# A change to a kernel

A Trainium2 kernel in raw Bass. Each change is traced through the code before it is run; then its result is given, and at the end why.

## The inputs

From the reference program:

~~~python
kernel_name = 'mk_seq_postln_d1_jaxref_r8_e10f01'
~~~

The reference program's inputs, by name, type and shape:

~~~text
L0_attn_x: float32 [8, 512, 128]
L0_attn_Wq: float32 [128, 128]
L0_attn_bq: float32 [128]
L0_attn_Wk: float32 [128, 128]
L0_attn_bk: float32 [128]
L0_attn_Wv: float32 [128, 128]
L0_attn_bv: float32 [128]
L0_attn_Wo: float32 [128, 128]
L0_attn_bo: float32 [128]
L0_attn_phase_modulators: float32 [16, 16]
L0_attn_interference_weights: float32 [16]
L0_ffn_index_b: int32 [256]
L0_ffn_index_t: int32 [256]
L0_ffn_sw1: float32 [64, 128]
L0_ffn_sb1: float32 [64]
L0_ffn_sw2: float32 [64, 128]
L0_ffn_sb2: float32 [64]
L0_ffn_sw3: float32 [128, 64]
L0_ffn_sb3: float32 [128]
L0_ffn_s_ln_g: float32 [64]
L0_ffn_s_ln_b: float32 [64]
L0_ffn_sg_w: float32 [1, 128]
L0_ffn_sg_b: float32 [1]
L0_ffn_eg_w: float32 [8, 128]
L0_ffn_eg_b: float32 [8]
L0_ffn_exp_bias: float32 [8]
L0_ffn_ew1: float32 [8, 64, 128]
L0_ffn_eb1: float32 [8, 64]
L0_ffn_ew2: float32 [8, 64, 128]
L0_ffn_eb2: float32 [8, 64]
L0_ffn_ew3: float32 [8, 128, 64]
L0_ffn_eb3: float32 [8, 128]
L0_ffn_sel_ln_g: float32 [64]
L0_ffn_sel_ln_b: float32 [64]
~~~

## The kernel

This version passes the check below. Parts that the changes do not touch are left out, as marked.

~~~python
from contextlib import ExitStack
import numpy as np
import concourse.bass as bass
from concourse import mybir
ALU = mybir.AluOpType
ACT = mybir.ActivationFunctionType
AX = mybir.AxisListType
F32 = mybir.dt.float32
F32R = mybir.dt.float32r
I32 = mybir.dt.int32
I16 = mybir.dt.int16
BF16 = mybir.dt.bfloat16
P = 128
B, S, E = 8, 512, 128
H, D = 16, 8
W = 16
HID = 64
EXPERTS = 8
M = 256
NB = 4
NG = B // NB
T = S // P
GT = NB * T
NT = B * T
UNITS = NG * H
L = 32
SCALE = float(1.0 / np.sqrt(D))
EPS = 1e-5
MAGIC = float(1.5 * 2 ** 23)
TWO_PI_PARTS = (6.28125, 0.0019350051879882812, 3.019916050561733e-07)
RSQRT_MAGIC = float(0x5f3759df)
NEWTON_STEPS = 3
SLOTS = 3
W_GROUPS = [(0, 3), (3, 3), (6, 3), (9, 3), (12, 3), (15, 1)]
WA = W - 1
X_COLS = NB * S
SHARED_B = 2
ACT_LAST = T * X_COLS - (NB - SHARED_B) * S
PIECES = T + 1
LOG2_E = float(np.log2(np.e))
LOWEST_Y = -126.0
EXP2_A, EXP2_B, EXP2_C, EXP2_D = 5.5933580, 42.364143, 197.45122, 12068.066
EXP2_ONE = 12068.069
PIECE_OPS = 7
PIECE_LINKS = 5
PIECE_STEPS = {0: (0, 3), 1: (3, 5), 2: (5, 6), 3: (6, 8), 4: (8, 10), 5: (10, 12), 6: (12, 15), 7: (15, 18), 8: (18, 19),
               9: (19, 21), 10: (21, 22), 11: (22, 24), 12: (24, 27), 13: (27, 31), 14: (31, 35)}
PRODUCT_STEPS = {5: 0, 7: 1, 10: 2, 14: 3, WA + 1: 4}
COPY_STEPS = {2: 0, 5: 1, 8: 2, 11: 3, 14: 4, WA + 1: 5}
TURN_STEPS = {4: 0, 7: 1, 10: 2, 13: 3, WA: 4, WA + 2: 5}
LAST_PIECE_STEPS = {0: (0, 3), 1: (3, 5), 2: (5, 7), 3: (7, 10), 4: (10, 12), 5: (12, 15), 6: (15, 18), 7: (18, 20),
                    8: (20, 23), 9: (23, 26), 10: (26, 28), 11: (28, 31), 12: (31, 35)}
LAST_PRODUCT_STEPS = {4: 0, 7: 1, 9: 2, 12: 3, 14: 4}
LAST_COPY_STEPS = {2: 0, 5: 1, 8: 2, 11: 3, 13: 4, 14: 5}
LAST_TURN_STEPS = {4: 0, 7: 1, 10: 2, 13: 3, 14: 4, WA: 5}
NWG = len(W_GROUPS)
GROUP_AT = [0, 1, 2, 3, 5, 4]
FIRST_OF = {w0: g for g, (w0, n) in enumerate(W_GROUPS)}
LAST_OF = {w0 + n - 1: g for g, (w0, n) in enumerate(W_GROUPS)}
SLOT_OF = {w: w - w0 for w0, n in W_GROUPS for w in range(w0, w0 + n)}
def steps_of(u, usual, last):
    return last if u == UNITS - 1 else usual
def due(u, w, usual, last):
    now = [(v, steps_of(v, usual, last).get(w + (u - v) * WA)) for v in (u - 1, u) if 0 <= v < UNITS]
    return [(v, what) for v, what in now if what is not None]
R_M = D
R_AUG = D + 1
A = D + 1
VPAD = (SLOTS - 1) * A
LOOP_TILES, LOOP_CHUNKS = 2, GT // 2
TAIL_TILES, TAIL_CHUNKS = 4, GT // 4
HALF = TAIL_CHUNKS // 2
KERR = 2.7e-18 * 1e6
COS_ONE = 2.0 ** -12 / KERR * 0.99
B_LINKS = 5
FFW_LOADS = 15
E_LOADS = 16 * 11
ALL_STORED = 16 * (1 + LOOP_CHUNKS + 2)
MOE_DONE = 6
FF_STEPS = {12: 1, 13: 2, 14: 2.5, 15: 3, 16: 4, 23: 5, 24: 5.5, 25: 5.7, 27: 6, 28: 7, 29: 7.5}
NORMS = 3
EXPERTS_STEP = 8
FF_EXP_STEP = 19
def postln_kernel(nc, a):
    with ExitStack() as ctx:
        def sb(name, shape, dt=F32):
            return ctx.enter_context(nc.sbuf_tensor(name, shape, dt))
        def sem(name):
            return ctx.enter_context(nc.semaphore(name))
        x_group = sb("x_group", [P, NB * S])
        comb = sb("comb", [P, NT, E])
        s_t = sb("s_t", [P, 2, T * NB * S])
# ... lines 93 to 109 left out
        ln_one = sb("ln_one", [P, 1])
        ident = sb("ident", [P, P])
        w_qkv = sb("w_qkv", [P, 3, E])
        b_qkv = sb("b_qkv", [P, 3, H])
# ... lines 114 to 128 left out
        class Chunk:
            WIDTHS = (E, E, E, E, E, HID, HID, 6, 1, 1, 1, 1, 1)
            def __init__(self, k, buffers):
                self.k, self.buffers = k, buffers
                (self.xr, self.xb, self.tt, self.y, self.x1, self.u, self.e,
                 self.stats, self.mean, self.var, self.rstd, self.nt, self.shift) = buffers
                self.h, self.x1b = self.xr, self.y
            def part(self, t0, k):
                return Chunk(k, [b[:, t0:t0 + k, :] for b in self.buffers])
        def new_chunk(k, take):
            return Chunk(k, [take(k * n).rearrange("p (k n) -> p k n", k=k) for n in Chunk.WIDTHS])
# ... lines 140 to 142 left out
        def from_loop_memory(n):
            loop_taken[0] += n
            return loop_memory[:, loop_taken[0] - n:loop_taken[0]]
        loop_chunk = new_chunk(LOOP_TILES, from_loop_memory)
        comb_chunk = loop_chunk.tt
        x_bo = x_group[:].rearrange("p (k e) -> p k e", e=E)
        flat_probs = probs[:].rearrange("p a n -> p (a n)")
        flat_s = s_t[:].rearrange("p a n -> p (a n)")
        taken = [0]
        def scratch(n):
            taken[0] += n
            return flat_s[:, taken[0] - n:taken[0]]
        MT = M // P
        EC = EXPERTS * HID // P
        tail_taken = [0]
        def from_tail_memory(n):
            if tail_taken[0] + n > 2 * T * NB * S:
                return scratch(n)
            tail_taken[0] += n
            return flat_probs[:, tail_taken[0] - n:tail_taken[0]]
# ... lines 163 to 168 left out
        G = 1 + EXPERTS
# ... lines 170 to 198 left out
        psum = ctx.enter_context(nc.psum_tensor("psum", [P, 8, S], F32))
# ... lines 200 to 203 left out
        def products_of(v, wg):
            return psum[:, 7, :] if wg == NWG - 1 else o_ps[(v * (NWG - 1) + wg) % 2]
        names = ("x_loaded_0 x_loaded_1 x_loaded_2 x_loaded_3 x2_loaded w_staged ffw_copied ffw_shifted qk_projected w_summed_copied sw3_zeroed w_loaded ffw_loaded pm_loaded xg_loaded masks_zeroed b_loaded masks_ready xn_stored "
# ... lines 207 to 211 left out
                 "qa_ready st_done st_copied exp_done pv_done o_copied ot_done rz_done norm_done sum_done comb_done chain "
                 "ffw_turned ffw_ready xr_loaded bo_loaded bo_added xb_done residual_done xb_ready cs_ready x1_ready x1_stored y2_ready out_stored "
                 "ff_pe1 ff_pe2 ff_pe3 ff_pe4 ff_pe6 ff_pe7 ff_dve1 ff_dve3 ff_dve4 ff_dve5 ff_dve6 ff_exp "
                 "x1b_ready stats_ready rstd_chain rstd_ready ln_ready x1_act tt_act piece_ready piece_used piece_chain u_act y2_act").split()
# ... lines 216 to 219 left out
        def on_all(ap, n):
            return ap.rearrange("(o n) -> o n", o=1).broadcast_to([P, n])
        def chunk_of(c):
            return tail.part(c * TAIL_TILES, TAIL_TILES), LOOP_CHUNKS + c, GT + c * TAIL_TILES
        def tail_bank(stage, c):
            if stage == 6:
                bank = (0, 1, 3, 0)[c]
                return psum[:, bank, c // 3 * (S // 2):(c // 3 + 1) * (S // 2)]
            return psum[:, (0 if stage in (1, 3) else 4) + c, :]
        def one_way(eng):
            eng.wait_ge(s["flag_ready"], 1)
            return eng.value_load(flag[0:1, 0:1], min_val=0, max_val=1)
        class Linked:
            def __init__(self, dve, chain, base):
                self.dve, self.chain, self.base, self.n = dve, chain, base, 0
            def __call__(self, ins, fill=None, at=0):
                self.n += 1
                ins.then_inc(self.chain, 1)
                if fill is not None:
                    fill(at)
                self.dve.wait_ge(self.chain, self.base + self.n)
        C_WAVE = 12
        C_TILE = W * C_WAVE
        C_UNIT = T * C_TILE
        def cos_pe(pe):
            with pe.Fori(0, UNITS) as u:
# ... lines 246 to 248 left out
                for i in range(3):
                    for b in range(NB):
                        last = nc.tensor.matmul(prep[L * b:L * b + L, i, :], w_head[:, 0, i, :],
                                                x_group[:, b * S:(b + 1) * S], start=True, stop=True)
                last.then_inc(s["c_proj"], 1)
                pe.wait_ge(s["c_qkv"], u + 1)
                for qt in range(T):
                    last = nc.tensor.transpose(prep[:, 3, qt * P:(qt + 1) * P], v_t[:, qt * P:(qt + 1) * P], ident[:])
                last.then_inc(s["c_vturned"], 1)
                pe.wait_ge(s["c_v"], u + 1)
                for qt in range(T):
                    n1 = u * T + (qt + 1)
                    for b in range(NB):
                        last = nc.tensor.matmul(prep[:, b, :], q_t[L * b:L * b + D, qt * P:(qt + 1) * P],
                                                k_t[L * b:L * b + D, :], start=True, stop=True)
                    last.then_inc(s["c_scores"], 1)
                    pe.wait_ge(s["c_sum"], n1)
                    for b in range(NB):
                        for kt in range(T):
                            last = nc.tensor.transpose(psum[:, 4 + b, kt * P:(kt + 1) * P],
                                                       wave[4][:, b, kt * P:(kt + 1) * P], ident[:])
                    last.then_inc(s["c_turned"], 1)
                    pe.wait_ge(s["c_copied"], n1)
# ... lines 272 to 277 left out
        def cos_act(act):
            with act.Fori(0, UNITS) as u:
                for qt in range(T):
                    with act.Fori(0, W) as w:
                        t1 = (u * T + qt) * W + w + 1
                        act.wait_ge(s["c_angle"], t1)
                        nc.scalar.activation(wave[2], wave[1], ACT.Sin, bias=half_pi[:, 0:1], scale=-1.0).then_inc(s["c_cos"], 1)
                        act.wait_ge(s["c_max"], t1)
                        for b in range(NB):
                            last = nc.scalar.activation(wave[3][:, b, :], wave[2][:, b, :], ACT.Exp, bias=cos_small[:, 0, b:b + 1],
                                                        accum_out=cos_small[:, 1, b:b + 1])
                        last.then_inc(s["c_exp"], 1)
        def cos_dve(dve):
            with dve.Fori(0, UNITS) as u:
# ... lines 292 to 298 left out
                for qt in range(T):
# ... lines 300 to 303 left out
                    with dve.Fori(0, W) as w:
# ... lines 305 to 318 left out
                        link(nc.vector.tensor_tensor(wave[2], wave[2], wave[0], ALU.mult))
                        nc.vector.tensor_reduce(cos_small[:, 0, :], wave[2], AX.X, ALU.max, negate=True).then_inc(s["c_max"], 1)
                        dve.wait_ge(s["c_exp"], t1)
                        link(nc.vector.reciprocal(cos_small[:, 2, :], cos_small[:, 1, :]))
# ... lines 323 to 342 left out
        def _(sp):
# ... lines 344 to 346 left out
            for i, name in enumerate(("L0_ffn_index_b", "L0_ffn_index_t")):
                sp.dma_start(index[:, i, :], a[name].rearrange("(j p) -> p j", p=P), allow_slow_non_contiguous=True) \
                    .then_inc(s["i_loaded"], 16)
            sp.wait_ge(s["sw3_zeroed"], 1)
# ... lines 351 to 356 left out
            for half in range(2):
                for i, name in enumerate(("L0_ffn_s_ln_g", "L0_ffn_s_ln_b")):
                    sp.dma_start(ln_col[half * HID:(half + 1) * HID, i:i + 1], a[name].rearrange("(h o) -> h o", o=1),
                                 allow_slow_non_contiguous=True).then_inc(s["ffw_loaded"], 16)
            sp.wait_ge(s["x_copied"], NT // 4)
            sp.dma_start(a["x_next"], x_next).then_inc(s["xn_stored"], 16)
            sp.wait_ge(s["xn_stored"], 16)
            fast = one_way(sp)
            with sp.If(fast == 1):
                sp.wait_ge(s["proj_done"], H)
                sp.dma_start(x_group[:], a["x_next"]).then_inc(s["xg_loaded"], 16)
            with sp.Else():
                sp.wait_ge(s["c_proj"], H)
                sp.dma_start(x_group[:], a["x_next"]).then_inc(s["xg_loaded"], 16)
            with sp.Fori(0, LOOP_CHUNKS - 1) as k:
                tile = bass.ds(k * LOOP_TILES, LOOP_TILES)
# ... lines 373 to 410 left out
        def _(pool):
            nc.gpsimd.memset(ident[:], 0.0).then_inc(s["masks_zeroed"], 1)
            nc.gpsimd.memset(minus_half[:], -0.5)
            nc.gpsimd.memset(quarter[:], 0.25)
            nc.gpsimd.memset(one_row[:], 1.0)
            nc.gpsimd.memset(w_head[:], 0.0).then_inc(s["masks_zeroed"], 1)
            pool.wait_ge(s["masks_zeroed"], 2)
            nc.gpsimd.affine_select(out=ident[:], in_=ident[:], compare_op=ALU.not_equal, fill=1.0, base=0,
                                    pattern=[[-1, P]], channel_multiplier=1).then_inc(s["masks_ready"], 1)
            def stage(n, p, done=s["staged"]):
                h = n % H
                nc.gpsimd.tensor_copy(w_head[:, p, :, 0:D], w_qkv[:, :, bass.ds(h * D, D)])
                if done is s["c_staged"]:
                    nc.gpsimd.tensor_copy(c2_head[:, p, :], c2[:, :, bass.ds(h, 1)])
                nc.gpsimd.tensor_copy(b_head[:, p, :], b_qkv[:, :, bass.ds(h, 1)]).then_inc(done, 1)
# ... lines 426 to 443 left out
            def add_rows(ch, k, loaded):
                pool.wait_ge(s["xr_loaded"], loaded)
                nc.gpsimd.tensor_tensor(ch.xb, ch.xr, rows[:, BO:BO + 1, :].broadcast_to([P, ch.k, E]), ALU.add) \
                    .then_inc(s["xb_ready"], 1)
            def add_sb3(ch, k):
                pool.wait_ge(s["x1_ready"], k + 1)
                nc.gpsimd.tensor_tensor(ch.x1b, ch.x1, rows[:, SB3:SB3 + 1, :].broadcast_to([P, ch.k, E]), ALU.add) \
                    .then_inc(s["x1b_ready"], 1)
# ... lines 452 to 459 left out
            with pool.If(fast == 1):
# ... lines 461 to 480 left out
                with pool.Fori(H // 2, H - 1) as i:
                    pair_of_units(1, i)
                pair_of_units(1, H - 1, last=True)
            with pool.Else():
                pool.wait_ge(s["st_copied"], T)
# ... lines 486 to 550 left out
            def exp_of_h(ch, k):
                act.wait_ge(s["ff_dve4"], k + 1)
                nc.scalar.activation(ch.e, ch.h[:, :, 0:HID], ACT.Exp, scale=-1.0).then_inc(s["ff_exp"], 1)
# ... lines 554 to 577 left out
            def copy_tile(stage, c, done, n=TAIL_TILES):
                ch, k, t0 = chunk_of(c)
                act.wait_ge(s[f"ff_pe{stage}"], k + 1)
                nc.scalar.activation(ch.tt[:, 0:n, :].rearrange("p k e -> p (k e)"), tail_bank(stage, c)[:, 0:n * E], ACT.Copy) \
                    .then_inc(s[done], 1)
            def scale_tiles(src, dst, chunks, done):
                for c in chunks:
                    for j in range(c * TAIL_TILES, (c + 1) * TAIL_TILES):
                        last = nc.scalar.activation(dst[:, j, :], src[:, j, :], ACT.Identity, bias=tail.shift[:, j, :],
                                                    scale=tail.rstd[:, j, :])
                    last.then_inc(s[done], 1)
# ... lines 589 to 648 left out
        def piece_pe(pe, n, u):
            pe.wait_ge(s["piece_ready"], u * PIECES + (n + 2))
            if n == 0:
                pe.wait_ge(s["o_copied"], max(u * NWG + 1, 2))
            wg, kt = (NWG - 1, n) if n < T else (LAST_OF[WA - 1], T - 1)
            c0 = VPAD if n < T else VPAD - A * SLOT_OF[WA - 1]
            for b in range(NB) if n < T else range(SHARED_B, NB):
                at = b * S if n < T else (b - SHARED_B) * S
                last = nc.tensor.matmul(products_of(u, wg)[L * b:L * b + SLOTS * A, :],
                                        v_pad[:, u % 2, b * T + kt, c0:c0 + SLOTS * A],
                                        x_p[:, at:at + S], start=(n == 0), stop=(n == T - 1 or (n == T and u < UNITS - 1)))
            last.then_inc(s["piece_used"], 1)
        def turn_x(pe, g, b, bank):
            for j in range(T):
                last = nc.tensor.transpose(psum[:, bank, j * P:(j + 1) * P], x_rows[:, g * GT + b * T + j, :], ident[:])
            last.then_inc(s["x_turned"], 1)
        def prep_pe(pe, step, n, p, group, first=False):
            def banks(j):
                return psum[:, 4:8, :] if first and j % 2 else prep
            if step == 1:
# ... lines 669 to 673 left out
                for i in range(3):
                    for b in range(NB):
                        if first and i == 0:
                            pe.wait_ge(s["x_copied"], b + 1)
                        last = nc.tensor.matmul(psum[L * b:L * b + L, 5 if first and i == 2 else i, :], w_head[:, p, i, :],
                                                x_group[:, b * S:(b + 1) * S], start=True, stop=True)
                    if first and i == 1:
                        last.then_inc(s["qk_projected"], 1)
                last.then_inc(s["proj_done"], 1)
                if first:
                    pe.wait_ge(s["ones_ready"], 1)
                    nc.tensor.matmul(psum[:, 7, 0:2 * E], ones, w_sq, start=True, stop=True).then_inc(s["w_summed"], 1)
            if 2 <= step < 2 + T:
                qt = step - 2
# ... lines 688 to 693 left out
                for b in range(NB):
                    last = nc.tensor.matmul(banks(qt)[:, b, :], q_t[L * b:L * b + D, qt * P:(qt + 1) * P],
                                            k_t[L * b:L * b + D, :], start=True, stop=True)
                last.then_inc(s["scores_done"], 1)
            if step == 2 + T:
                pe.wait_ge(s["max_done"], n * T + T - int(first))
                for qt in range(T):
                    nc.tensor.transpose(prep[:, 1, qt * P:(qt + 1) * P], v_t[:, qt * P:(qt + 1) * P], ident[:])
                if first:
                    pe.wait_ge(s["x2_loaded"], 16)
                    for b in range(2):
                        turn_x(pe, 1, b, 2 + b)
                    pe.wait_ge(s["max_done"], T)
                for qt in range(T):
                    last = nc.tensor.transpose(prep[:, 0, qt * P:(qt + 1) * P], m_pad[:, qt, :], ident[:])
                last.then_inc(s["mrow_done"], 1)
                if first:
                    for b in range(2, NB):
                        turn_x(pe, 1, b, 2 + b)
                    pe.wait_ge(s["ffw_loaded"], 16 * FFW_LOADS)
                    nc.tensor.transpose(psum[:, 6, 0:P], sw12, ident[:])
                    nc.tensor.transpose(psum[:, 6, P:2 * P], sw3[:, 0, :, :].rearrange("p a h -> p (a h)"), ident[:])
                    nc.tensor.transpose(psum[:, 6, 2 * P:3 * P], sw3[:, 1, :, :].rearrange("p a h -> p (a h)"), ident[:]) \
                        .then_inc(s["ffw_turned"], 1)
                    pe.wait_ge(s["ffw_copied"], 1)
                    nc.tensor.matmul(psum[:, 6, 3 * P:4 * P], ln_col[:, 1:2].broadcast_to([P, P]), sw3_t[:, 0, :],
                                     start=True, stop=True).then_inc(s["ffw_shifted"], 1)
            if 4 + T <= step < 4 + 2 * T:
                kt = step - 4 - T
                if kt == 0:
                    pe.wait_ge(s["qa_ready"], n + 1)
                    if first:
                        pe.wait_ge(s["x_copied"], NB + 2)
                elif first and kt == 1:
                    pe.wait_ge(s["x_copied"], 2 * NB)
                    pe.wait_ge(s["ffw_ready"], 1)
                elif first:
                    pe.wait_ge(s["st_copied"], kt - 1)
                else:
                    pe.wait_ge(s["st_copied"], n * T + kt)
                for b in range(NB):
                    last = nc.tensor.matmul(banks(kt)[:, b, :], k_t[L * b:L * b + R_AUG, kt * P:(kt + 1) * P],
                                            q_t[L * b:L * b + R_AUG, :], start=True, stop=True)
                last.then_inc(s["st_done"], 1)
        def prep_dve(dve, step, n, p, first=False):
            def banks(j):
                return psum[:, 4:8, :] if first and j % 2 else prep
            if step == 1 and first:
                dve.wait_ge(s["staged"], 1)
                dve.wait_ge(s["qk_projected"], 1)
                nc.vector.tensor_scalar(q_t[:], prep[:, 0, :], b_head[:, p, 0:1], SCALE, ALU.add, ALU.mult)
                nc.vector.tensor_scalar(k_t[:], prep[:, 1, :], b_head[:, p, 1:2], None, ALU.add).then_inc(s["qkv_ready"], 1)
                dve.wait_ge(s["proj_done"], 1)
                nc.vector.tensor_scalar(v_t[:], psum[:, 5, :], b_head[:, p, 2:3], None, ALU.add)
                dve.wait_ge(s["w_summed"], 1)
                nc.vector.tensor_copy(w_sums, psum[:, 7, 0:2 * E]).then_inc(s["w_summed_copied"], 1)
            elif step == 1:
                dve.wait_ge(s["proj_done"], n + 1)
                nc.vector.tensor_scalar(v_t[:], prep[:, 2, :], b_head[:, p, 2:3], None, ALU.add)
                nc.vector.tensor_scalar(q_t[:], prep[:, 0, :], b_head[:, p, 0:1], SCALE, ALU.add, ALU.mult)
                nc.vector.tensor_scalar(k_t[:], prep[:, 1, :], b_head[:, p, 1:2], None, ALU.add).then_inc(s["qkv_ready"], 1)
            if 2 <= step < 2 + T:
                qt = step - 2
                dve.wait_ge(s["scores_done"], n * T + (qt + 1))
                nc.vector.tensor_reduce(m_pad[:, qt, :].rearrange("p (b l) -> p b l", l=L)[:, :, R_M:R_M + 1],
                                        banks(qt), AX.X, ALU.max, negate=True).then_inc(s["max_done"], 1)
            if step == 2 + T:
                dve.wait_ge(s["mrow_done"], n + 1)
                nc.vector.tensor_copy(v_pad[:, p, :, VPAD:VPAD + A].rearrange("p (b t) e -> p t b e", b=NB),
                                      prep[:, 1, :].rearrange("p (t b l) -> p t b l", t=T, b=NB)[:, :, :, 0:A])
                dve.wait_ge(s["qkv_ready"], n + 1)
                nc.vector.tensor_tensor(q_t[:], prep[:, 0, :], q_t[:], ALU.add).then_inc(s["qa_ready"], 1)
            if 4 + T <= step < 4 + 2 * T:
                kt = step - 4 - T
                dve.wait_ge(s["st_done"], n * T + (kt + 1))
                nc.vector.tensor_copy(s_t[:, p, kt * NB * S:(kt + 1) * NB * S],
                                      banks(kt).rearrange("p b q -> p (b q)")).then_inc(s["st_copied"], 1)
        def tile_of(bank, j, n=E):
            return bank[:, j * E:j * E + n]
        def ff_pe(pe, stage, ch, k, bank, source=None, ready=None, biased=False):
            if stage == 1:
                for j in range(ch.k):
                    last = nc.tensor.transpose(tile_of(bank, j), source[:, j, :], ident[:])
                last.then_inc(s["ff_pe1"], 1)
            if stage == 2:
                pe.wait_ge(s["ff_dve1"], k + 1)
                for j in range(ch.k):
                    last = nc.tensor.matmul(tile_of(bank, j), ch.tt[:, j, :], w_o[:], start=True, stop=True)
                last.then_inc(s["ff_pe2"], 1)
            if stage == 3:
                pe.wait_ge(*(ready or (s["x1_ready"], k + 1)))
                for j in range(ch.k):
                    last = nc.tensor.transpose(tile_of(bank, j), ch.x1[:, j, :], ident[:])
                last.then_inc(s["ff_pe3"], 1)
            if stage == 4:
                pe.wait_ge(*(ready or (s["ff_dve3"], k + 1)))
                for j in range(ch.k):
                    last = nc.tensor.matmul(tile_of(bank, j), ch.tt[:, j, :], sw12_t[:], start=not biased,
                                            stop=not biased or j == ch.k - 1)
                last.then_inc(s["ff_pe4"], 1)
            if stage == 6:
                pe.wait_ge(*(ready or (s["ff_dve5"], k + 1)))
                for j in range(ch.k // 2):
                    last = nc.tensor.transpose(tile_of(bank, j), ch.u[:, 2 * j:2 * j + 2, :].rearrange("p a h -> p (a h)"),
                                               ident[:])
                last.then_inc(s["ff_pe6"], 1)
            if stage == 7:
                pe.wait_ge(s["ff_dve6"], k + 1)
                for j in range(ch.k):
                    last = nc.tensor.matmul(tile_of(bank, j), ch.tt[:, j // 2, :], sw3_t[:, j % 2, :], start=True, stop=True)
                last.then_inc(s["ff_pe7"], 1)
        def silu_times(link, ch):
            nc.vector.tensor_tensor(ch.u, ch.h[:, :, 0:HID], ch.h[:, :, HID:E], ALU.mult)
            link(nc.vector.tensor_scalar(ch.e, ch.e, 1.0, None, ALU.add))
            link(nc.vector.reciprocal(ch.e, ch.e))
            link(nc.vector.tensor_tensor(ch.u, ch.u, ch.e, ALU.mult))
        def tile_stats(ch, src):
            for j in range(ch.k):
                last = nc.vector.bn_stats(ch.stats[:, j, :], src[:, j, :])
            return last
        def rstd_of(link, ch, n, fill=None, fills=0):
            def filled(at):
                return {'fill': fill, 'at': at} if at < fills else {}
            var, y, t = ch.var, ch.rstd, ch.nt
            mean_e, sq_e, mean_o, sq_o = (ch.stats[:, :, i:i + 1] for i in (1, 2, 4, 5))
            nc.vector.tensor_tensor(ch.mean, mean_e, mean_o, ALU.add)
            nc.vector.tensor_tensor(t, mean_e, mean_o, ALU.subtract)
            link(nc.vector.tensor_tensor(var, sq_e, sq_o, ALU.add), **filled(0))
            nc.vector.tensor_scalar(ch.mean, ch.mean, 0.5, None, ALU.mult)
            nc.vector.tensor_scalar(var, var, 1.0 / n, EPS, ALU.mult, ALU.add)
            link(nc.vector.scalar_tensor_tensor(out=y, in0=t, scalar=0.25, in1=t, op0=ALU.mult, op1=ALU.mult), **filled(1))
            link(nc.vector.tensor_tensor(var, var, y, ALU.add), **filled(2))
            link(nc.vector.tensor_scalar(t.bitcast(I32), var.bitcast(I32), 1, None, ALU.logical_shift_right), **filled(3))
            link(nc.vector.tensor_scalar(y.bitcast(I32), t.bitcast(I32), -1.0, RSQRT_MAGIC, ALU.mult, ALU.add), **filled(4))
            for _ in range(NEWTON_STEPS):
                link(nc.vector.scalar_tensor_tensor(out=t, in0=y, scalar=-0.5, in1=y, op0=ALU.mult, op1=ALU.mult))
                link(nc.vector.tensor_tensor(t, t, var, ALU.mult))
                link(nc.vector.scalar_tensor_tensor(out=y, in0=t, scalar=1.5, in1=y, op0=ALU.add, op1=ALU.mult))
        def scaled(ch, src, dst):
            for j in range(ch.k):
                last = nc.vector.tensor_scalar(dst[:, j, :], src[:, j, :], ch.mean[:, j, :], ch.rstd[:, j, :],
                                               ALU.subtract, ALU.mult)
            return last
        def scaled_by_pool(dve, ch, src, dst, k, norm):
            dve.wait_ge(s["rstd_ready"], k * NORMS + norm + 1)
            return scaled(ch, src, dst)
        def ff_dve(dve, stage, ch, k, bank, link):
            src = bank[:, 0:ch.k * E].rearrange("p (k e) -> p k e", e=E)
            if stage == 1:
                dve.wait_ge(s["ff_pe1"], k + 1)
                nc.vector.tensor_copy(ch.tt, src).then_inc(s["ff_dve1"], 1)
            if stage == 2:
                dve.wait_ge(s["ff_pe2"], k + 1)
                dve.wait_ge(s["xb_ready"], k + 1)
                dve.wait_ge(s["x1_stored"], k * 16 + 16)
                dve.wait_ge(s["out_stored"], k * 16 + 16)
                link(nc.vector.tensor_tensor(ch.y, src, ch.xb, ALU.add))
                tile_stats(ch, ch.y).then_inc(s["stats_ready"], 1)
            if stage == 2.5:
                scaled_by_pool(dve, ch, ch.y, ch.x1, k, 0).then_inc(s["x1_ready"], 1)
            if stage == 3:
                dve.wait_ge(s["ff_pe3"], k + 1)
                nc.vector.tensor_copy(ch.tt, src).then_inc(s["ff_dve3"], 1)
            if stage == 4:
                dve.wait_ge(s["ff_pe4"], k + 1)
                nc.vector.tensor_tensor(ch.h, src, rows[:, SB12:SB12 + 1, :].broadcast_to([P, ch.k, E]), ALU.add) \
                    .then_inc(s["ff_dve4"], 1)
            if stage == 5:
                dve.wait_ge(s["ff_exp"], k + 1)
                silu_times(link, ch)
            if stage == 5.5:
                tile_stats(ch, ch.u).then_inc(s["stats_ready"], 1)
            if stage == 5.7:
                scaled_by_pool(dve, ch, ch.u, ch.u, k, 1).then_inc(s["ff_dve5"], 1)
            if stage == 6:
                dve.wait_ge(s["ff_pe6"], k + 1)
                nc.vector.tensor_copy(ch.tt[:, 0:ch.k // 2, :], src[:, 0:ch.k // 2, :]).then_inc(s["ff_dve6"], 1)
            if stage == 7:
                dve.wait_ge(s["ff_pe7"], k + 1)
                dve.wait_ge(s["x1b_ready"], k + 1)
                link(nc.vector.tensor_tensor(ch.xb, src, ch.x1b, ALU.add))
                tile_stats(ch, ch.xb).then_inc(s["stats_ready"], 1)
            if stage == 7.5:
                scaled_by_pool(dve, ch, ch.xb, ch.y, k, 2).then_inc(s["y2_ready"], 1)
        CHUNK_LINKS = 1 + 3 + 1
        STAGES = (1, 2, 2.5, 3, 4, 5, 5.5, 5.7, 6, 7, 7.5)
        def tail_pe(pe):
            def chunk_stage(stage, c, ready=None):
                ch, k, t0 = chunk_of(c)
                ff_pe(pe, stage, ch, k, tail_bank(stage, c), comb[:, t0:t0 + ch.k, :], ready)
            pe.wait_ge(s["comb_done"], UNITS)
            pe.wait_ge(s["y2_ready"], LOOP_CHUNKS + 1)
            for stage in (1, 2):
                for c in range(TAIL_CHUNKS):
                    chunk_stage(stage, c)
            for c in range(TAIL_CHUNKS):
                pe.wait_ge(s["residual_done"], c + 1)
                nc.tensor.matmul(tail_bank(4, c).rearrange("p (k e) -> p k e", e=E), one_row[0:1, :],
                                 rows[0:1, SB12:SB12 + 1, :].broadcast_to([1, TAIL_TILES, E]), start=True, stop=False)
            for c in range(TAIL_CHUNKS):
                chunk_stage(3, c, (s["x1_act"], c - HALF + 1) if c >= HALF else None)
            for c in range(TAIL_CHUNKS):
                ch, k, t0 = chunk_of(c)
                ff_pe(pe, 4, ch, k, tail_bank(4, c), None, (s["tt_act"], c - HALF + 1) if c >= HALF else None, biased=True)
            pe.wait_ge(s["gathered"], 16 * MT)
            for j in range(MT):
                last = nc.tensor.transpose(tile_of(psum[:, 3, :], j), moe.x1[:, j, :], ident[:])
            last.then_inc(s["m_pe"], 1)
            pe.wait_ge(s["ew_ready"], 1)
            pe.wait_ge(s["m_act"], 1)
            gate_bank = psum[:, 3, MT * E:MT * (E + G)]
            nc.tensor.matmul(gate_bank.rearrange("p (j g) -> p j g", g=G), one_row[0:1, :],
                             gate_b[0:1, 0:G].rearrange("p (o g) -> p o g", o=1).broadcast_to([1, MT, G]), start=True, stop=False)
            for j in range(MT):
                last = nc.tensor.matmul(gate_bank[:, j * G:(j + 1) * G], moe.tt[:, j, :], gate_t, start=False, stop=(j == MT - 1))
            last.then_inc(s["m_pe"], 1)
            for j in range(MT):
                nc.tensor.matmul(tile_of(psum[:, 2, :], j), moe.tt[:, j, :], sw12_t[:], start=True, stop=True)
            for i in range(2):
                for j in range(MT):
                    pe.wait_ge(s["ff_dve4"], LOOP_CHUNKS + 2 * i + j + 1)
                    last = nc.tensor.matmul(psum[:, 4 + 2 * i + j, :], moe.tt[:, j, :],
                                            ew_t[:, i * EC:(i + 1) * EC, :].rearrange("p c d -> p (c d)"), start=True, stop=True)
            last.then_inc(s["m_pe"], 1)
            for c in range(TAIL_CHUNKS):
                if c == 2:
                    pe.wait_ge(s["m_act"], 2)
                if c == 3:
                    pe.wait_ge(s["ff_dve6"], LOOP_CHUNKS + 1)
                chunk_stage(6, c, (s["u_act"], c - HALF + 1) if c >= HALF else None)
            pe.wait_ge(s["m_dve"], 1)
            for c in range(TAIL_CHUNKS):
                chunk_stage(7, c)
            experts_turn_pe(pe)
            experts_down_pe(pe)
        def residual_dve(dve):
            dve.wait_ge(s["bo_loaded"], 16)
            nc.vector.tensor_tensor(x_bo, x_bo, rows[:, BO:BO + 1, :].broadcast_to([P, GT, E]), ALU.add).then_inc(s["bo_added"], 1)
        def experts_memory_dve():
            nc.vector.memset(ew_t[:, 3 * EC, :], 0.0).then_inc(s["e_zeroed"], 1)
            nc.vector.memset(zx, 0.0)
        def experts_weights_dve(dve):
            dve.wait_ge(s["ew_turned"], 1)
            for i in range(3):
                nc.vector.tensor_copy(ew_t[:, i * EC:(i + 1) * EC, :].rearrange("p c d -> p (c d)"), psum[:, i, :])
            nc.vector.tensor_copy(gate_t, psum[:, 3, 0:G]).then_inc(s["ew_ready"], 1)
        def experts_weights_pe(pe):
            pe.wait_ge(s["e_loaded"], E_LOADS)
            for i in range(3):
                for c in range(EC):
                    nc.tensor.transpose(tile_of(psum[:, i, :], c), ew[:, i, c, :], ident[:])
            nc.tensor.transpose(psum[:, 3, 0:G], gate_rows[0:G, :], ident[0:G, 0:G]).then_inc(s["ew_turned"], 1)
        def experts_turn_pe(pe):
            pe.wait_ge(s["m_dve"], 4)
            nc.tensor.transpose(tile_of(psum[:, 2, :], 0), moe.u[:, 0:MT, :].rearrange("p a h -> p (a h)"), ident[:])
            for j in range(MT):
                for c in range(EC):
                    nc.tensor.transpose(tile_of(psum[:, j, :], c), zx[:, j, c, :], ident[:])
                last = nc.tensor.transpose(tile_of(psum[:, 2, :], 1 + j), zx[:, j, EC, :], ident[:])
            last.then_inc(s["m_pe"], 1)
        def experts_down_pe(pe):
            pe.wait_ge(s["m_dve"], 5)
            for j in range(MT):
                nc.tensor.matmul(tile_of(psum[:, 3, :], j), moe.tt[:, 0, :], sw3_t[:, j, :], start=True, stop=True)
            for j in range(MT):
                for c in range(EC + 1):
                    last = nc.tensor.matmul(tile_of(psum[:, 3, :], MT + j), zx_t[:, j, c, :], ew_t[:, 2 * EC + c, :],
                                            start=(c == 0), stop=(c == EC))
            last.then_inc(s["m_pe"], 1)
        def wide(ap, n):
            return ap.broadcast_to([P, MT, n])
        def two(bank):
            return bank[:, 0:MT * E].rearrange("p (j e) -> p j e", e=E)
        mask = chosen.rearrange("p j (e o) -> p j e o", o=1).broadcast_to([P, MT, EXPERTS, HID])
        def experts_hidden_dve(dve, link):
            def by_expert(ap):
                return ap.rearrange("p j (e h) -> p j e h", h=HID)
            dve.wait_ge(s["m_act"], 2)
            scores = gates[:, :, 1:G]
            link(nc.vector.tensor_tensor(biased, scores, wide(gate_b[:, G:G + EXPERTS].rearrange("p (o g) -> p o g", o=1), EXPERTS),
                                         ALU.add))
            link(nc.vector.tensor_reduce(best, biased, AX.X, ALU.max))
            link(nc.vector.tensor_tensor(chosen, biased, best.broadcast_to([P, MT, EXPERTS]), ALU.is_ge))
            link(nc.vector.tensor_tensor(chosen, chosen, wide(order[:].rearrange("p (o g) -> p o g", o=1), EXPERTS), ALU.mult))
            link(nc.vector.tensor_reduce(best, chosen, AX.X, ALU.max))
            link(nc.vector.tensor_tensor(chosen, chosen, best.broadcast_to([P, MT, EXPERTS]), ALU.is_equal))
            dve.wait_ge(s["m_pe"], 3)
            nc.vector.tensor_tensor(moe.h[:, 0:MT, :], two(psum[:, 2, :]), wide(rows[:, SB12:SB12 + 1, :], E), ALU.add)
            for i in range(2):
                last = nc.vector.tensor_tensor(hx[:, i, :, :], psum[:, 4 + 2 * i:6 + 2 * i, :],
                                               wide(eb12[:, i:i + 1, :], EXPERTS * HID), ALU.add)
            last.then_inc(s["m_dve"], 1)
            dve.wait_ge(s["m_dve"], 1)
            for i in range(2):
                last = nc.vector.tensor_tensor(by_expert(hx[:, i, :, :]), by_expert(hx[:, i, :, :]), mask, ALU.mult)
            link(last)
            for n in (EXPERTS // 2, EXPERTS // 4):
                link(nc.vector.tensor_tensor(hx[:, :, :, 0:n * HID], hx[:, :, :, 0:n * HID], hx[:, :, :, n * HID:2 * n * HID], ALU.add))
            nc.vector.tensor_tensor(moe.h[:, MT:2 * MT, :].rearrange("p j (i h) -> p i j h", h=HID), hx[:, :, :, 0:HID],
                                    hx[:, :, :, HID:2 * HID], ALU.add).then_inc(s["m_dve"], 1)
            link(nc.vector.tensor_tensor(biased, scores, chosen, ALU.mult))
            nc.vector.tensor_copy(pair[:, :, 0:1], gates[:, :, 0:1])
            link(nc.vector.tensor_reduce(pair[:, :, 1:2], biased, AX.X, ALU.add))
            link(nc.vector.tensor_reduce(best, pair, AX.X, ALU.max))
            nc.vector.tensor_tensor(pair, pair, best.broadcast_to([P, MT, 2]), ALU.subtract).then_inc(s["m_dve"], 1)
            dve.wait_ge(s["m_dve"], 2)
            link(nc.vector.tensor_tensor(moe.u, moe.h[:, :, 0:HID], moe.h[:, :, HID:E], ALU.mult))
            dve.wait_ge(s["m_act"], 3)
            link(nc.vector.tensor_tensor(moe.u, moe.u, moe.e, ALU.mult))
        def experts_down_dve(dve, link, rest_piece, rest_out):
            for j in range(MT):
                nc.vector.tensor_tensor(zx[:, j, 0:EC, :].rearrange("p c (e h) -> p (c e) h", h=HID), mask[:, j, :, :],
                                        moe.u[:, MT + j:MT + j + 1, :].broadcast_to([P, EXPERTS, HID]), ALU.mult)
            nc.vector.tensor_copy(zx[:, :, EC, 0:EXPERTS], chosen).then_inc(s["m_dve"], 1)
            rest_piece(4)
            rest_piece(5)
            dve.wait_ge(s["m_act"], 4)
            link(nc.vector.tensor_reduce(best, pair, AX.X, ALU.add))
            link(nc.vector.reciprocal(best, best))
            link(nc.vector.tensor_tensor(pair, pair, best.broadcast_to([P, MT, 2]), ALU.mult))
            dve.wait_ge(s["m_pe"], 4)
            nc.vector.tensor_copy(moe.tt[:, 0, :], psum[:, 2, 0:P])
            nc.vector.tensor_copy(zx_t[:, :, EC, :], psum[:, 2, P:(1 + MT) * P].rearrange("p (j e) -> p j e", e=P))
            for j in range(MT):
                last = nc.vector.tensor_copy(zx_t[:, j, 0:EC, :].rearrange("p c n -> p (c n)"), psum[:, j, :])
            last.then_inc(s["m_dve"], 1)
            rest_out()
        def experts_sum_dve(dve, link):
            dve.wait_ge(s["m_pe"], 5)
            link(nc.vector.tensor_tensor(moe.xb[:, 0:MT, :], two(psum[:, 3, :]), wide(rows[:, SB3:SB3 + 1, :], E), ALU.add))
            for j in range(MT):
                last = nc.vector.scalar_tensor_tensor(out=moe.xb[:, j, :], in0=moe.xb[:, j, :], scalar=pair[:, j, 0:1],
                                                      in1=moe.x1[:, j, :], op0=ALU.mult, op1=ALU.add)
            link(last)
            for j in range(MT):
                last = nc.vector.scalar_tensor_tensor(out=moe.xb[:, j, :], in0=tile_of(psum[:, 3, :], MT + j), scalar=pair[:, j, 1:2],
                                                      in1=moe.xb[:, j, :], op0=ALU.mult, op1=ALU.add)
            link(last)
        def tail_dve(dve):
            link = Linked(dve, s["chain"], LOOP_CHUNKS * CHUNK_LINKS)
            chunks = [chunk_of(c)[:2] for c in range(TAIL_CHUNKS)]
            def src(stage, c):
                return tail_bank(stage, c).rearrange("p (k e) -> p k e", e=E)
            def shifts(ch):
                nc.vector.scalar_tensor_tensor(out=ch.shift, in0=ch.mean, scalar=-1.0, in1=ch.rstd,
                                               op0=ALU.mult, op1=ALU.mult).then_inc(s["ln_ready"], 1)
            dve.wait_ge(s["bo_added"], 1)
            for c, (ch, k) in enumerate(chunks):
                dve.wait_ge(s["ff_pe2"], k + 1)
                nc.vector.tensor_tensor(ch.y, src(2, c), x_bo[:, c * TAIL_TILES:(c + 1) * TAIL_TILES, :], ALU.add) \
                    .then_inc(s["residual_done"], 1)
                if c:
                    dve.wait_ge(s["residual_done"], c)
                    tile_stats(chunks[c - 1][0], chunks[c - 1][0].y)
            dve.wait_ge(s["residual_done"], TAIL_CHUNKS)
            link(tile_stats(chunks[-1][0], chunks[-1][0].y))
            rstd_of(link, rest, E)
            shifts(rest)
            for ch, k in chunks[:HALF]:
                scaled(ch, ch.y, ch.x1).then_inc(s["x1_ready"], 1)
            for c, (ch, k) in enumerate(chunks[:HALF]):
                dve.wait_ge(s["ff_pe3"], k + 1)
                nc.vector.tensor_copy(ch.tt, src(3, c)).then_inc(s["ff_dve3"], 1)
            for c, (ch, k) in enumerate(chunks):
                dve.wait_ge(*((s["x1_act"], c - HALF + 1) if c >= HALF else (s["x1_ready"], k + 1)))
                last = nc.vector.tensor_tensor(ch.x1b, ch.x1, rows[:, SB3:SB3 + 1, :].broadcast_to([P, ch.k, E]), ALU.add)
            link(last)
            for c, (ch, k) in enumerate(chunks):
                dve.wait_ge(s["ff_exp"], k + 1)
                link(nc.vector.tensor_tensor(ch.u, src(4, c)[:, :, 0:HID], ch.e, ALU.mult))
                nc.vector.tensor_tensor(ch.u, src(4, c)[:, :, HID:E], ch.u, ALU.mult).then_inc(s["ff_dve4"], 1)
                if c:
                    dve.wait_ge(s["ff_dve4"], k)
                    tile_stats(chunks[c - 1][0], chunks[c - 1][0].u)
            dve.wait_ge(s["ff_dve4"], LOOP_CHUNKS + TAIL_CHUNKS)
            link(tile_stats(chunks[-1][0], chunks[-1][0].u))
            rstd_of(link, rest, HID)
            shifts(rest)
            for ch, k in chunks[:HALF]:
                scaled(ch, ch.u, ch.u).then_inc(s["ff_dve5"], 1)
            experts_hidden_dve(dve, link)
            def rest_piece(n):
                c, after = n // 2, n % 2
                ch, k = chunks[c]
                if after == 0:
                    dve.wait_ge(s["ff_pe7"], k + 1)
                    nc.vector.tensor_tensor(ch.xb, src(7, c), ch.x1b, ALU.add).then_inc(s["xb_done"], 1)
                else:
                    dve.wait_ge(s["xb_done"], c + 1)
                    last = tile_stats(ch, ch.xb)
                    if c == TAIL_CHUNKS - 1:
                        link(last)
            link(tile_stats(moe, moe.u))
            rstd_of(link, moe, HID, rest_piece, 4)
            link(scaled(moe, moe.u, moe.u))
            expert = moe.part(MT, MT)
            link(nc.vector.tensor_tensor(expert.u, expert.u, wide(rows[:, LN_X:LN_X + 1, 0:HID], HID), ALU.mult))
            link(nc.vector.tensor_tensor(expert.u, expert.u, wide(rows[:, LN_X:LN_X + 1, HID:E], HID), ALU.add))
            def rest_out():
                rest_piece(6)
                rest_piece(7)
                rstd_of(link, rest, E)
                shifts(rest)
                for ch, k in chunks[:HALF]:
                    scaled(ch, ch.xb, ch.y).then_inc(s["y2_ready"], 1)
            experts_down_dve(dve, link, rest_piece, rest_out)
            experts_sum_dve(dve, link)
            done = moe.part(0, MT)
            link(tile_stats(done, done.xb))
            rstd_of(link, done, E)
            scaled(done, done.xb, done.y).then_inc(s["m_dve"], 1)
        @block.tensor
        def _(pe):
# ... lines 1107 to 1110 left out
            for step in range(W):
                prep_pe(pe, step, 0, 0, 0, first=True)
            fast = one_way(pe)
            with pe.If(fast == 1):
                def turn_products(v, at):
                    n1 = v * NWG + (at + 1)
                    pe.wait_ge(s["o_copied"], n1 + 2)
                    pe.wait_ge(s["norm_done"], n1)
                    for qt in range(T):
                        last = nc.tensor.transpose(psum[:, 6, qt * P:(qt + 1) * P],
                                                   o_sb[:, at % 2, qt * P:(qt + 1) * P], ident[:])
                    last.then_inc(s["ot_done"], 1)
                for u in range(UNITS):
                    g, p, k = u // H, u % 2, (u - H) // 2
                    def ff_step(m):
                        if g == 1 and m in FF_STEPS:
                            stage = FF_STEPS[m]
                            if stage == 1:
                                pe.wait_ge(s["cs_ready"], k + 1)
                            if stage in (1, 6):
                                pe.wait_ge(s["st_copied"], min(u + 1, UNITS - 1) * T + T)
                            ff_pe(pe, stage, loop_chunk, k, ff_bank, comb_chunk)
# ... lines 1133 to 1170 left out
        def _(dve):
# ... lines 1172 to 1196 left out
            nc.vector.scalar_tensor_tensor(out=pm[:, 2, :], in0=pm[:, 0, :], scalar=-1.0, in1=pm[:, 0, :],
                                           op0=ALU.mult, op1=ALU.max).then_inc(s["c2_step"], 1)
            by_batch = ident[:].rearrange("p (b l) -> p b l", l=L)
            dve.wait_ge(s["masks_ready"], 1)
            link = Linked(dve, s["b_step"], 0)
# ... lines 1202 to 1204 left out
            for b in range(NB):
                dve.wait_ge(s["x_turned"], b + 1)
                nc.vector.tensor_copy(x_group[:, b * S:(b + 1) * S], psum[:, NB + b, :]).then_inc(s["x_copied"], 1)
            dve.wait_ge(s["b_loaded"], 16 * 3)
            by_dim = row_dim.rearrange("p (i o d) -> p i o d", i=1, o=1).broadcast_to([P, 3, H, D])
# ... lines 1210 to 1219 left out
            def bound_of_scores():
                link = Linked(dve, s["bound_chain"], 0)
                link(nc.vector.tensor_tensor(b_sq, b_rows[:, 0:2, :], b_rows[:, 0:2, :], ALU.mult))
                dve.wait_ge(s["r_max"], 1)
                link(nc.vector.scalar_tensor_tensor(out=w_sums, in0=w_sums, scalar=x_sq[:, NT:NT + 1],
                                                    in1=b_sq.rearrange("p i e -> p (i e)"), op0=ALU.mult, op1=ALU.add))
                link(nc.vector.tensor_reduce(by_head, w_sums.rearrange("p (i h d) -> p i h d", i=2, d=D), AX.X, ALU.add))
                link(nc.vector.tensor_tensor(by_head[:, 0, :], by_head[:, 0, :], by_head[:, 1, :], ALU.mult))
                link(nc.vector.tensor_reduce(by_head[:, 1, 0:1], by_head[:, 0, :], AX.X, ALU.max))
                nc.vector.tensor_scalar(flag[:], by_head[:, 1, 0:1], COS_ONE / (4 * SCALE * SCALE), None, ALU.is_le) \
                    .then_inc(s["flag_ready"], 1)
            for step in range(W):
                if step == 2 + T:
                    bound_of_scores()
                    dve.wait_ge(s["c2_step"], 7)
                    nc.vector.tensor_scalar(c2_last[:], c2[:, WA - 1:W, :], LOG2_E, None, ALU.mult).then_inc(s["piece_used"], 1)
                prep_dve(dve, step, 0, 0, first=True)
                if step == 3:
                    dve.wait_ge(s["x_squared"], 1)
# ... lines 1239 to 1250 left out
                def copy_products(v, at):
                    wg = GROUP_AT[at]
                    if wg == NWG - 1:
                        dve.wait_ge(s["piece_used"], v * PIECES + (T + 1))
                    else:
                        dve.wait_ge(s["pv_done"], v * WA + (sum(W_GROUPS[wg]) + 3))
                        if wg == LAST_OF[WA - 1]:
                            dve.wait_ge(s["piece_used"], v * PIECES + (PIECES + 1))
                    nc.vector.tensor_copy(o_sb[:, at % 2, :], products_of(v, wg)).then_inc(s["o_copied"], 1)
# ... lines 1260 to 1332 left out
_INS = ['L0_attn_x', 'L0_attn_Wq', 'L0_attn_bq', 'L0_attn_Wk', 'L0_attn_bk', 'L0_attn_Wv', 'L0_attn_bv', 'L0_attn_Wo',
# ... lines 1334 to 1337 left out
_OUT = (8, 512, 128)
def kernel(**inputs):
# ... lines 1340 to 1345 left out
    for name in _INS:
        x = _np.ascontiguousarray(inputs[name])
        arrays[f"in_{name}_dram"] = x
        args[name] = nc.dram_tensor(f"in_{name}_dram", x.shape, _mybir.dt.from_np(x.dtype), kind="ExternalInput").ap()
    args["x1"] = nc.dram_tensor("x1_dram", (4096, 128), _mybir.dt.float32, kind="Internal").ap()
    args["x_next"] = nc.dram_tensor("x_next_dram", (128, 2048), _mybir.dt.float32, kind="Internal").ap()
    args["out"] = nc.dram_tensor("out_0_dram", _OUT, _mybir.dt.float32, kind="ExternalOutput").ap()
# ... lines 1353 to 1356 left out
~~~

## The check

Each version is built for the chip and then run in the instruction-level simulator with its race detector on. The run must end, and the outputs must be finite and agree with the reference within bounds. A version can fail by a data race, a semaphore race, a deadlock, NaN or inf, wrong values, a read of memory that it has not written, or a refusal by the build. The simulator fills memory that was never written with NaN and refuses most reads of bytes that still belong to an earlier tile. The race detector takes semaphore waits and drains, with what follows from them, as order. Queue order serves between TensorE's matmuls and transposes, except in the row-tile case below; on another engine it does not order a compute instruction's write after an earlier compute instruction's read, whatever the distance. It also counts as data races, when nothing orders them, two engines on one PSUM bank and 32-partition quadrant, reads included; two matmuls from different row tiles of one tiling mode into one bank and quadrant; and two Pool instructions in which different Q7 cores both read or both write the same 16 partitions, the cores being counted from each operand's start partition. A wait on an engine's compute instruction covers its earlier compute instructions. Most reads of SBUF or PSUM bytes last written under another tensor's name are refused, padding included.

## Change 1, to the kernel above

~~~diff
--- before.py
+++ after.py
@@ -877,6 +877,9 @@
                 scaled_by_pool(dve, ch, ch.xb, ch.y, k, 2).then_inc(s["y2_ready"], 1)
         CHUNK_LINKS = 1 + 3 + 1
         STAGES = (1, 2, 2.5, 3, 4, 5, 5.5, 5.7, 6, 7, 7.5)
+        def keep_warm(bank, n):
+            for _ in range(n):
+                nc.tensor.matmul(psum[:, bank, :], ident[:], x_group[:, 0:S], start=True, stop=True)
         def tail_pe(pe):
             def chunk_stage(stage, c, ready=None):
                 ch, k, t0 = chunk_of(c)
@@ -895,6 +898,8 @@
             for c in range(TAIL_CHUNKS):
                 ch, k, t0 = chunk_of(c)
                 ff_pe(pe, 4, ch, k, tail_bank(4, c), None, (s["tt_act"], c - HALF + 1) if c >= HALF else None, biased=True)
+            pe.wait_ge(s["bo_added"], 1)
+            keep_warm(1, 5)
             pe.wait_ge(s["gathered"], 16 * MT)
             for j in range(MT):
                 last = nc.tensor.transpose(tile_of(psum[:, 3, :], j), moe.x1[:, j, :], ident[:])
@@ -924,7 +929,9 @@
             pe.wait_ge(s["m_dve"], 1)
             for c in range(TAIL_CHUNKS):
                 chunk_stage(7, c)
+            keep_warm(0, 8)
             experts_turn_pe(pe)
+            keep_warm(7, 1)
             experts_down_pe(pe)
         def residual_dve(dve):
             dve.wait_ge(s["bo_loaded"], 16)
~~~

### Trace

1. The hunks in order.
 - Hunk 1 adds `keep_warm(bank, n)`: n matmuls with stationary `ident[:]` [128,128] and moving `x_group[:, 0:S]` [128,512], writing all 512 columns of one PSUM bank on 128 partitions. It increments no semaphore.
 - Hunk 2 adds a PE wait on `bo_added` >= 1, then `keep_warm(1, 5)`, after stage 4.
 - Hunk 3 adds `keep_warm(0, 8)` between stage 7 and `experts_turn_pe`, and `keep_warm(7, 1)` between `experts_turn_pe` and `experts_down_pe`.

2. Operands. Both inputs lie in SBUF and are F32, since `sb` defaults to F32. The output is 512 fp32, which is one bank and the size limit per matmul. `start=True, stop=True` leaves nothing to accumulate. The shapes are legal.

3. Who writes `x_group[:, 0:S]` last? `residual_dve` updates `x_bo`, a view of `x_group`, and increments `bo_added`. The new wait puts PE's read after that. Could the wait hang? `tail_dve` itself begins with `dve.wait_ge(s["bo_added"], 1)`, and PE has already met `residual_done` 1 to 4, incremented after it. The wait is already satisfied. No printed line writes `x_group` later. The allocations in lines 163 to 198 are left out and are not guessed at.

4. Bank 1 under `keep_warm(1, 5)`. Constants: T = 4, GT = 16, TAIL_CHUNKS = 4, HALF = 2. `tail_bank` gives banks 0..3 for stages 1 and 3, with stage 3 of c=1 in bank 1. Its reader is `nc.vector.tensor_copy(ch.tt, src(3, c)).then_inc(s["ff_dve3"], 1)`. Is that read finished? Stage 4 for c=1 waits `ff_dve3` at k+1 before `keep_warm` is issued. The next user is stage 6 of c=1, a later PE write; matmuls start and complete in program order. Bank 1 closes.

5. Bank 0 under `keep_warm(0, 8)`. Stage 6 puts c=0 in columns 0:256 and c=3 in columns 256:512. Each is copied out to `ch.tt` before `ff_dve6` counts it, and stage 7 waits `ff_dve6` at k+1 for every c, c=3 included, since it reads that `tt`. The ACT call that counts it lies in left-out lines, but stage 7 depends on that copied data. The next user is `experts_turn_pe` on the same queue: transposes into `psum[:, 0, ...]` with start behaviour of their own. DVE reads bank 0 only after `m_pe` 4, incremented by the last of those transposes. Bank 0 is free here.

6. Bank 7 under `keep_warm(7, 1)`. What does it hold? For stage 7, `tail_bank` returns `psum[:, 4 + c, :]`: c=0 bank 4, c=1 bank 5, c=2 bank 6, c=3 bank 7. So bank 7 holds the last chunk's down-projection. Its reader is `nc.vector.tensor_tensor(ch.xb, src(7, c), ch.x1b, ALU.add)` in `rest_piece(6)`, where c = 6 // 2 = 3.

7. When does `rest_piece(6)` run? The calls are:
 - `rstd_of(link, moe, HID, rest_piece, 4)` consumes pieces 0 to 3, as `fills=4` (banks 4 and 5).
 - `experts_down_dve` increments `m_dve` (hx is 1, moe.h 2, pair 3, zx 4), then runs `rest_piece(4)` and `rest_piece(5)` for bank 6.
 - It then waits `m_pe` 4, copies out banks 2, 0 and 1, increments `m_dve` to 5, and only then calls `rest_out()`, whose first action is `rest_piece(6)`.

8. When does PE write bank 7? `experts_turn_pe` waits `m_dve` 4 and issues its transposes, the last incrementing `m_pe` (x1 turn 1, gate 2, experts 3, turn 4). The `keep_warm` matmul follows with no wait. `pe.wait_ge(s["m_dve"], 5)` stands after it, and even `m_dve` 5 precedes the read of bank 7.

9. Does anything order the two? From PE to DVE: DVE's `m_pe` 4 wait is met by the transpose before the matmul, so it does not cover the matmul. DVE's `ff_pe7` wait is met by stage 7, earlier still. The next PE increment is `m_pe` 5, waited for in `experts_sum_dve`, after `rest_out`. From DVE to PE: PE's latest wait is `m_dve` 4, before `rest_piece(6)`. No order exists either way, and both touch bank 7 on all four quadrants. The Trainium skill's PSUM page says a TensorE write against a VectorE read on one bank and quadrant at once is a collision, unless a semaphore guards it.

10. What does the value do? DVE has long copies to make between `m_pe` 4 and piece 6, so the matmul likely lands first, leaving identity times `x_group[:, 0:512]` where the products for chunk 3 stood. That would also give finite wrong values; the unordered pair itself exists on every schedule.

11. Other effects: no added semaphore increment, no cycle, no new tensor. Banks 0 and 1 stand clear. The bank 7 matmul against `rest_piece(6)` is certain to be unordered, and the race detector meets it ahead of an output comparison. The forecast is a data race on PSUM bank 7, with wrong values as its consequence if it went unreported.

Verdict before the run: it fails with a data race (chance of passing: 3 in 100).

### Result

The version failed with a data race.

~~~text
PsumBankConflict: PSUM bank conflict (core 0): DVE READ(psum) and the earlier PE WRITE(psum) both use PSUM bank 7, partitions 0-31, and nothing orders them: the earlier instruction is PE instruction #10890 and engine DVE is only synchronized with PE instructions through #10889.
Prior Instruction I-14268 :  PE Matmult out=[dt.float32@psum_set+3584:[[4096, 128], [1, 512]]] in=[dt.float32@x_group_set:[[2048, 128], [1, 512]], dt.float32@ident_set:[[128, 128], [1, 128]]] start_tensor_calc=True stop_tensor_calc=True tile_size=(128, 128) tile_position=(0, 0) 
Current Instruction I-20677 : DVE TensorTensor wait:S[ff_pe7]>=12 out=[dt.float32@probs_set+4096:[[16384, 128], [1, 512]]] in=[dt.float32@psum_set+3584:[[4096, 128], [1, 512]], dt.float32@probs_set+9216:[[16384, 128], [1, 512]]] op=AluOpType.add  update:S[xb_done]++1
~~~

## Trying a fix

Steps 6 to 9 found it: PE #10890 is `keep_warm(7, 1)`; the DVE read waiting `ff_pe7` >= 12 is `rest_piece(6)`. The filler needs a bank already drained; bank 4 is, since `rest_piece(0)` reads it before `m_dve` 4, which PE has awaited.

~~~diff
--- before.py
+++ after.py
@@ -932,5 +932,5 @@
             keep_warm(0, 8)
             experts_turn_pe(pe)
-            keep_warm(7, 1)
+            keep_warm(4, 1)
             experts_down_pe(pe)
         def residual_dve(dve):
~~~

The wait for `m_dve` 4 in `experts_turn_pe` covers the earlier DVE reads of bank 4, stage 7 of chunk 0 and `hx` included, and no printed line uses bank 4 afterwards. No count changes. The remaining risk is a left-out reader of bank 4, or a fault later in the run around bank 0 or `x_group` that this stop hid; neither seems likely. Chance of passing: 92 in 100.

The patched version passed the check.

The pass confirms that bank 4 is free at that point in the simulator; the patched version was not run on a chip. The patch cures the fault: the filler keeps its place and size, no wait is added and no overlap is given up. By the printed lines bank 5 would serve as well (not run), since `rest_piece(2)` reads chunk 1's products there before `m_dve` 4. The forecast's doubt about left-out readers met no complaint.

## Why change 1 failed

The rule, from the check and the Trainium skill's PSUM page, is that two engines on one bank and quadrant need an order between them. Before the change, no PE write followed stage 7 into bank 7, so the late read by `rest_piece(6)` was safe without a further wait.

A chip would be harmed (not run): the matmul is a full overwrite, so landing before the read it destroys chunk 3's products, and overlapping the read it raises `PSUM_COLLISION`, by the same page.

The trace in hindsight. The forecast was right, and steps 6 to 9 decided it. Step 3 set aside the unprinted allocations, and step 5 leaned on an ACT call in left-out lines. The patched version keeps `keep_warm(1, 5)` and `keep_warm(0, 8)`, so its pass settles both doubts as far as the simulator checks. Step 10's guess that the matmul lands first fits the message, which calls the PE write the earlier one; the values that would result were not compared, since the run stopped at the conflict.

To carry over. When dummy matmuls are added to keep TensorE busy, find the other engines' accesses to the PSUM bank and quadrants that they write, and check that waits, present or added, order each access before or after them. The last read of data that is still needed must come before. A semaphore posted by the PE instruction just before the dummy does not cover the dummy.
